# A change to a kernel

A Trainium2 kernel in raw Bass. Each change is traced through the code before it is run; then its result is given, and at the end why.

## The inputs

From the reference program:

~~~python
kernel_name = 'mk_xattn_ffn_d2_seqx_r8_df4a0a'
~~~

The reference program's inputs, by name, type and shape:

~~~text
x: float32 [64, 64, 128]
ctx_768: float32 [64, 64, 96]
mask_BxS_bf1: bool [64, 64]
mask_BxS2_bf1: bool [64, 64]
L0_xattn_Wq: float32 [128, 128]
L0_xattn_Wk: float32 [96, 128]
L0_xattn_Wv: float32 [96, 128]
L0_xattn_W_film_in: float32 [128, 256]
L0_xattn_b_film_in: float32 [256]
L0_xattn_W_film_out: float32 [128, 256]
L0_xattn_b_film_out: float32 [256]
L0_xattn_g_norm_in: float32 [128]
L0_xattn_b_norm_in: float32 [128]
L0_xattn_g_norm_out: float32 [128]
L0_xattn_b_norm_out: float32 [128]
L0_xattn_g_ffn: float32 [128]
L0_xattn_b_ffn: float32 [128]
L0_xattn_W1: float32 [128, 512]
L0_xattn_b1: float32 [512]
L0_xattn_W2: float32 [512, 128]
L0_xattn_b2: float32 [128]
L0_xattn_log_dt: float32 [128]
L0_xattn_A_re: float32 [128, 64]
L0_xattn_A_im: float32 [128, 64]
L0_xattn_C_re: float32 [128, 64]
L0_xattn_C_im: float32 [128, 64]
L0_xattn_D_skip: float32 [128]
L0_xattn_mod_gate: float32 []
L0_ffn_rw1: float32 [128, 512]
L0_ffn_rb1: float32 [512]
L0_ffn_rw2: float32 [512, 8]
L0_ffn_rb2: float32 [8]
L0_ffn_ew1: float32 [8, 128, 512]
L0_ffn_eb1: float32 [8, 512]
L0_ffn_ew2: float32 [8, 512, 128]
L0_ffn_eb2: float32 [8, 128]
L1_xattn_Wq: float32 [128, 128]
L1_xattn_bq: float32 [128]
L1_xattn_Wk: float32 [96, 128]
L1_xattn_bk: float32 [128]
L1_xattn_Wv: float32 [96, 128]
L1_xattn_bv: float32 [128]
L1_xattn_Wo: float32 [128, 128]
L1_xattn_bo: float32 [128]
L1_xattn_scale: float32 [1]
L1_ffn_Wg: float32 [8, 128]
L1_ffn_W1: float32 [8, 256, 128]
L1_ffn_b1: float32 [8, 256]
L1_ffn_A1: float32 [8, 16, 128]
L1_ffn_B1: float32 [8, 256, 16]
L1_ffn_W2: float32 [8, 128, 256]
L1_ffn_b2: float32 [8, 128]
L1_ffn_A2: float32 [8, 16, 256]
L1_ffn_B2: float32 [8, 128, 16]
L1_ffn_W3: float32 [8, 256, 128]
L1_ffn_b3: float32 [8, 256]
L1_ffn_A3: float32 [8, 16, 128]
L1_ffn_B3: float32 [8, 256, 16]
~~~

## The kernel

This version passes the check below. Parts that the changes do not touch are left out, as marked.

~~~python
from contextlib import ExitStack
import numpy as np
import concourse.bass as bass
from concourse import mybir
F32 = mybir.dt.float32
U8 = mybir.dt.uint8
I32 = mybir.dt.int32
U32 = mybir.dt.uint32
F32R = mybir.dt.float32r
ALU = mybir.AluOpType
ACT = mybir.ActivationFunctionType
AX = mybir.AxisListType
P = 128
B, T, D = 64, 64, 128
DC = 96
NT = B * T // P
TB = 4
NBLK = NT // TB
# ... lines 19 to 22 left out
HID = 512
NE = 8
CAP = 512
# ... lines 26 to 39 left out
class Steps:
    def __init__(self, eng, sem):
        self.eng, self.sem, self.n = eng, sem, 0
    def did(self, ins):
        ins.then_inc(self.sem, 1)
        self.n += 1
    def wait(self):
        self.eng.wait_ge(self.sem, self.n)
    def then(self, ins):
        self.did(ins)
        self.wait()
# ... lines 51 to 58 left out
class Marks:
    def __init__(self, eng, sem):
        self.eng, self.sem, self.n = eng, sem, 0
    def did(self, ins):
        ins.then_inc(self.sem, 1)
        self.n += 1
        return self.n
    def wait(self, n):
        self.eng.wait_ge(self.sem, n)
class Chip:
    def __init__(self, nc, ctx):
        self.nc, self.ctx = nc, ctx
        self.own, self.before = [], []
    def sb(self, name, shape, dt=F32, ctx=None):
        return (ctx or self.ctx).enter_context(self.nc.sbuf_tensor(name, shape, dt))
    def ps(self, name, shape, ctx, dt=F32):
        return ctx.enter_context(self.nc.psum_tensor(name, shape, dt))
    def sem(self, name):
        self.own.append(self.nc.alloc_semaphore(name=name))
        return self.own[-1]
# ... lines 79 to 83 left out
        self.own, self.before = [], self.own
# ... lines 85 to 103 left out
def after(eng, sem, n):
    if not isinstance(n, int) or n > 0:
        eng.wait_ge(sem, n)
def wide(ap, shape):
    return ap.to_broadcast(shape)
# ... lines 109 to 124 left out
class Fold:
    NC = HE // P
    DEPTH = 3
    def __init__(self, C, A, G, ctx):
        self.A, self.G = A, G
        NC = self.NC
        def sb(name, shape, n):
            return [C.sb(f"fold_{name}{j}", shape, ctx=ctx) for j in range(n)]
# ... lines 133 to 136 left out
        self.pst = C.ps("fold_pst", [P, 4, P], ctx)
# ... lines 138 to 145 left out
    def sync(self, sp):
        A, NC = self.A, self.NC
        def part(dst, src):
# ... lines 149 to 164 left out
        j, A = e % self.DEPTH, self.A
# ... lines 166 to 177 left out
    def product(self, pe, e):
        b, j, NC, ident = e % self.DEPTH, e % 2, self.NC, self.G.ident
# ... lines 180 to 203 left out
        G = self.G
# ... lines 205 to 208 left out
def setup(nc, C, A, G):
    with ExitStack() as ctx:
# ... lines 211 to 227 left out
        w2 = {"mv": C.sb("w_mv2", [P, NT, 2], ctx=ctx), "v": C.sb("w_v2", [P, NT], ctx=ctx), "a": w["a"], "rstd": G.rstd2, "half": G.half}
        w["half"] = G.half
        psv = C.ps("psv", [P, 512], ctx)
        pst = psv[:, 256:512]
# ... lines 232 to 238 left out
        with nc.Block() as block:
            @block.sync
            def _(sp):
# ... lines 242 to 252 left out
                for b2 in range(2):
                    src = bass.AP(m.tensor, b2 * T, [[0, T], [2 * T, NT], [1, T]])
                    sp.dma_start(mk8[T * b2:T * b2 + T, :, :], src).then_inc(s["masks"], 16)
                sp.dma_start(tm8[:], A["mask_BxS_bf1"].rearrange("(n b) t -> n (b t)", b=2)).then_inc(s["masks"], 16)
                loads = [(G.gin[:], A["L0_xattn_g_norm_in"].partition_broadcast(P)),
# ... lines 258 to 267 left out
            def _(pool):
# ... lines 269 to 282 left out
                step = Steps(pool, s["step"])
# ... lines 284 to 297 left out
                row = G.filmw[DC:DC + 1, :]
# ... lines 299 to 326 left out
            def _(act):
# ... lines 328 to 331 left out
                for name, (at, n) in VEC.items():
                    src = A[name]
                    if len(src.shape) == 1:
                        src = src.rearrange("(c p) -> c p", p=D)
                    else:
                        src = src.rearrange("e (c p) -> (e c) p", p=D)
# ... lines 338 to 368 left out
            def _(dve):
# ... lines 370 to 378 left out
                TT, TS = dve.tensor_tensor, dve.tensor_scalar
# ... lines 380 to 450 left out
def first_attention(nc, C, A, G):
    scale = 1.0 / float(np.sqrt(DH0).astype(np.float32))
    with ExitStack() as ctx:
# ... lines 454 to 456 left out
        xf, cf = two("xf", [D, P]), two("cf", [DC, P])
# ... lines 458 to 462 left out
        xn = C.sb("xn", [P, D], ctx=ctx)
# ... lines 464 to 474 left out
        with nc.Block() as block:
            @block.sync
            def _(sp):
                def rows(t):
# ... lines 479 to 565 left out
            def _(act):
                act.preload_act_table(ACT.Exp)
                copy = lambda out, in_: act.activation(out, in_, ACT.Copy)
                def slot(x):
# ... lines 570 to 582 left out
                    if qk.real():
# ... lines 584 to 587 left out
                        for h in range(H0):
                            rows = slice(DH0 * h, DH0 * h + DH0)
# ... lines 590 to 603 left out
            def _(dve):
# ... lines 605 to 625 left out
                def slot(x):
# ... lines 627 to 637 left out
                    if p.real():
                        own.wait(masked)
                        summed = own.did(dve.tensor_reduce(rs[p.j][:, 0, :], pr[p.j][:], AX.X, ALU.add))
# ... lines 641 to 659 left out
def toeplitz(G, sp, row, done):
    src = bass.AP(G.kd.tensor, T - row, [[0, 2], [P, D], [1, T]])
    whole = G.toe[:]
    pitch = whole.ap[0][0]
    dst = bass.AP(whole.tensor, whole.offset + row * pitch, [[T * pitch, 2], [T, D], [1, T]])
    sp.dma_start(dst, src).then_inc(done, 16)
def convolution(nc, C, A, G):
    CH = 16
    NG = D // CH
    with ExitStack() as ctx:
# ... lines 670 to 679 stand in the diff
                    pool.tensor_tensor(G.XT[:, :, ch], G.XT[:, :, ch], yn[g % 2][:], ALU.add).then_inc(s["y_sum"], 1)
                    pool.wait_ge(s["y_sum"], g + 1)
            @block.tensor
            def _(pe):
                for g in range(NG):
                    after(pe, s["y_film"], g - 3)
                    for c in range(CH):
                        for b2 in range(2):
                            rows = slice(T * b2, T * b2 + T)
                            mm = pe.matmul(psy[g % 4][rows, c, :], G.toe[rows, g * CH + c, :], G.XM[rows, :, g * CH + c],
                                           start=True, stop=True)
                    mm.then_inc(s["y"], 1)
            @block.vector
            def _(dve):
                for g in range(NG + 1):
                    if g < NG:
                        dve.wait_ge(s["y"], g + 1)
                        after(dve, s["y_shift"], g - 1)
                        dve.tensor_tensor(ym[g % 2][:], psy[g % 4][:].rearrange("p c b -> p b c"),
                                          G.FO[:, :, g * CH:g * CH + CH], ALU.mult).then_inc(s["y_film"], 1)
                    if g > 0:
                        q = g - 1
                        dve.wait_ge(s["y_film"], q + 1)
                        after(dve, s["y_sum"], q - 1)
                        dve.tensor_tensor(yn[q % 2][:], ym[q % 2][:], G.FO[:, :, D + q * CH:D + q * CH + CH],
                                          ALU.add).then_inc(s["y_shift"], 1)
def combine_rows(nc, C, G):
    with ExitStack() as ctx:
        ya = C.sb("comb_y", [P, 2, NT, D], ctx=ctx)
        xs = [C.sb(f"comb_xs{j}", [P, TB, D], ctx=ctx) for j in range(2)]
# ... lines 710 to 716 stand in the diff
            return slice(b * TB, (b + 1) * TB)
        with nc.Block() as block:
            @block.sync
            def _(sp):
                for b in range(NBLK):
                    for k in range(2):
                        sp.dma_start(ya[:, k, tiles(b), :], planes[:, k, tiles(b), :]).then_inc(fetched[b], 16)
            @block.gpsimd
            def _(pool):
# ... lines 726 to 732 stand in the diff
                        after(pool, s["xs"], b - 2)
                        inverse_root(pool, step, ln[(b - 1) % 2], s["root"])
            @block.vector
            def _(dve):
                step = Steps(dve, s["dve"])
                for b in range(NBLK + 1):
                    if b < NBLK:
                        x = G.X[:, tiles(b), :]
                        dve.wait_ge(s["pair"], b + 1)
                        dve.tensor_tensor(x, x, ya[:, 0, tiles(b), :], ALU.add).then_inc(s["sum"], 1)
                        dve.wait_ge(s["sum"], b + 1)
                        after(dve, s["xs"], b - 1)
                        block_statistics(dve, step, x, ln[b % 2]).then_inc(s["var"], 1)
                    if b > 0:
                        q = b - 1
                        dve.wait_ge(s["root"], q + 1)
                        after(dve, s["turned"], q - 1)
                        normalise_block(dve, xs[q % 2], G.X[:, tiles(q), :], ln[q % 2]).then_inc(s["xs"], 1)
            @block.tensor
            def _(pe):
                for b in range(NBLK):
                    pe.wait_ge(s["xs"], b + 1)
                    after(pe, s["turned_sb"], b - 1)
                    for k in range(TB):
                        mm = pe.transpose(pst[b % 2][:, k * P:(k + 1) * P], xs[b % 2][:, k, :], G.ident[:])
# ... lines 758 to 766 stand in the diff
        full = {n: C.sb(tag + n, [P, NT] + k, ctx=ctx) for n, k in (("st", [6]), ("mv", [2]), ("v", []), ("rstd", []))}
        def part(b, n=1):
            return {k: m[:, b * TB:(b + n) * TB] for k, m in full.items()} | {"half": G.half}
        HALF = NBLK // 2
        pst = [C.ps(f"{tag}pst{j}", [P, TB * P], ctx) for j in range(2)]
        s = {n: C.sem(tag + n) for n in ("var", "root", "xs", "turned", "turned_sb", "dve", "pool")}
        with nc.Block() as block:
            @block.gpsimd
            def _(pool):
                step = Steps(pool, s["pool"])
                for half in range(2):
                    pool.wait_ge(s["var"], (half + 1) * HALF)
                    inverse_root(pool, step, part(half * HALF, HALF), s["root"])
            @block.vector
            def _(dve):
                step = Steps(dve, s["dve"])
                for b in range(NBLK):
                    block_statistics(dve, step, G.X[:, b * TB:(b + 1) * TB, :], part(b)).then_inc(s["var"], 1)
                for b in range(NBLK):
                    dve.wait_ge(s["root"], b // HALF + 1)
                    after(dve, s["turned"], b - 1)
                    normalise_block(dve, xs[b % 2], G.X[:, b * TB:(b + 1) * TB, :], part(b)).then_inc(s["xs"], 1)
            @block.tensor
            def _(pe):
                for b in range(NBLK):
                    pe.wait_ge(s["xs"], b + 1)
                    after(pe, s["turned_sb"], b - 1)
                    for k in range(TB):
                        mm = pe.transpose(pst[b % 2][:, k * P:(k + 1) * P], xs[b % 2][:, k, :], G.ident[:])
                    mm.then_inc(s["turned"], 1)
            @block.scalar
            def _(act):
                act.preload_act_table(ACT.Copy)
                for b in range(NBLK):
                    act.wait_ge(s["turned"], b + 1)
                    act.activation(G.XF[:, b * TB * P:(b + 1) * TB * P], pst[b % 2][:], ACT.Copy).then_inc(s["turned_sb"], 1)
# ... lines 803 to 819 left out
def gate(dve, step, w):
# ... lines 821 to 823 left out
    step.then(dve.tensor_tensor(w["gate"], a[:], wide(w["p"][:, 0, :].unsqueeze(2), full), ALU.mult))
    step.then(dve.tensor_tensor(w["gate"], w["gate"], w["e"][:], ALU.add))
def routing_memory(C, ctx, tag, G):
    w = {"m": C.sb(tag + "m", [P, 2, NT], ctx=ctx), "e": C.sb(tag + "e", [P, NT, NE], ctx=ctx),
         "idx": C.sb(tag + "idx", [P, NT], ctx=ctx), "d": C.sb(tag + "d", [P, NT], ctx=ctx),
         "oh": [C.sb(tag + f"oh{k}", [P, NT, NE], ctx=ctx) for k in range(2)],
         "p": C.sb(tag + "p", [P, 2, NT], ctx=ctx), "gate": G.gate[:]}
    return w
def first_mlp_and_router(nc, C, A, G):
    gv, bv = VEC["L0_xattn_g_ffn"][0], VEC["L0_xattn_b_ffn"][0]
    b1, rb1 = VEC["L0_xattn_b1"][0], VEC["L0_ffn_rb1"][0]
    NH = HID // P
# ... lines 836 to 846 stand in the diff
        st = [{n: C.sb(f"mlp_ln{q}_{n}", sh, ctx=ctx) for n, sh in (("st", [P, TB, 6]), ("mv", [P, TB, 2]), ("v", [P, TB]),
               ("a", [P, TB]), ("rstd", [P, TB]))} | {"half": G.half} for q in range(3)]
        lg = C.sb("rt_lg", [P, NT, NE], ctx=ctx)
# ... lines 850 to 852 left out
        NS2, NI = NE * CAP // P, 2 * NT
        count_i, count = (C.sb("rt_count" + n, [P, P], dt=k, ctx=ctx) for n, k in (("_i", I32), ("", F32)))
        name_i, name = (C.sb("rt_name" + n, [P, NI], dt=k, ctx=ctx) for n, k in (("_i", I32), ("", F32)))
        spare_i, spare = (C.sb("rt_spare" + n, [P, NS2], dt=k, ctx=ctx) for n, k in (("_i", I32), ("", F32)))
        slot, high, low = (C.sb("rt_" + n, [P, NI], ctx=ctx) for n in ("slot", "high", "low"))
# ... lines 858 to 876 stand in the diff
            return 0 <= t < NBLK
# ... lines 878 to 891 stand in the diff
                    q = NI * D // 4
                    sp.dma_start(cleared[:, k * q:(k + 1) * q], zeros[:]).then_inc(s["cleared"], 16)
                rows = G.rows.rearrange("(p t) d -> p t d", p=P)
                for b in range(NBLK):
                    sp.wait_ge(s["xn"], b + 1)
                    sp.dma_start(rows[:, b * TB:(b + 1) * TB, :], G.XT[:, b * TB:(b + 1) * TB, :]).then_inc(s["rows"], 16)
                sp.wait_ge(s["cleared"], 4 * 16)
# ... lines 899 to 915 stand in the diff
                            pool.wait_ge(var[q], b + 1)
                            inverse_root(pool, step, st[q], root[q])
                    if blk(t + 2):
                        rows = slice((t + 2) * TB, (t + 3) * TB)
# ... lines 920 to 934 stand in the diff
                        pe.wait_ge(s["xs"], t + 2)
                        after(pe, s["xf"], t + 1)
                        after(pe, s["xf1"], t - 2)
                        for k in range(TB):
                            mm = pe.transpose(pst[:, k * P:(k + 1) * P], xs[j][:, k, :], G.ident[:])
                        mm.then_inc(s["turned"], 1)
                    if blk(t):
                        pe.wait_ge(s["xf"], t + 1)
                        for c in range(NH):
                            after(pe, r_sb[c], t - 2)
                            pe.matmul(psh[c][:], w1[:, c * P:(c + 1) * P], xf[t % 2][:], start=True, stop=True).then_inc(h_ps[c], 1)
# ... lines 946 to 960 left out
                    if blk(t):
                        after(pe, s["y_taken"], t - 1)
                        for c in range(NH):
                            pe.wait_ge(h_sb[c], t + 1)
                            for k in range(TB):
                                mm = pe.matmul(psy[t % 2][:, k, :], hs[t % 2][:, c, k * P:(k + 1) * P], w2[:, c, :],
                                               start=(c == 0 and k == 0), stop=(c == NH - 1), skip_group_check=True)
                        mm.then_inc(s["y"], 1)
                    if blk(t - 2):
                        b = t - 2
                        pe.wait_ge(s["xf1"], b + 1)
                        for c in range(NH):
                            after(pe, h_sb[c], min(t + 1, NBLK))
                            pe.matmul(psh[c][:], rw1[:, c * P:(c + 1) * P], xf1[b % 2][:], start=True, stop=True).then_inc(r_ps[c], 1)
# ... lines 975 to 981 stand in the diff
                pe.matmul(psl[:, 1, :, :], G.ones[:], run[1][:], start=False, stop=True).then_inc(s["pos"], 1)
                pe.wait_ge(s["named"], 1)
# ... lines 984 to 991 stand in the diff
                for t in range(-1, NBLK + 3):
                    if blk(t + 1):
                        act.wait_ge(s["turned"], t + 2)
                        act.activation(xf[(t + 1) % 2][:], pst[:], ACT.Identity, scale=G.vec[:, gv:gv + 1],
                                       bias=G.vec[:, bv:bv + 1]).then_inc(s["xf"], 1)
                    if blk(t):
                        for c in range(NH):
                            act.wait_ge(h_ps[c], t + 1)
                            act.activation(hs[t % 2][:, c, :], psh[c][:], ACT.Gelu, bias=G.vec[:, b1 + c:b1 + c + 1]).then_inc(h_sb[c], 1)
                    if blk(t - 3):
                        b = t - 3
                        act.wait_ge(s["logits"], b + 1)
                        act.activation(lgt[:, b * TB:(b + 1) * TB, :].rearrange("p k t -> p (k t)"), psg[:], ACT.Copy).then_inc(s["logits_sb"], 1)
                    if blk(t - 2):
                        b = t - 2
                        act.wait_ge(s["turned1"], b + 1)
                        act.activation(xf1[b % 2][:], pst[:], ACT.Identity).then_inc(s["xf1"], 1)
                        for c in range(NH):
                            act.wait_ge(r_ps[c], b + 1)
# ... lines 1011 to 1020 stand in the diff
                        x, xt = (m[:, last * TB:(last + 1) * TB, :] for m in (G.X, G.XT))
                        dve.wait_ge(root[2], last + 1)
                        normalise_block(dve, xt, x, st[2]).then_inc(s["xn"], 1)
                    if blk(t + 2):
                        b = t + 2
                        x = G.XT[:, b * TB:(b + 1) * TB, :]
                        after(dve, s["xs"], b)
                        block_statistics(dve, step, x, st[0]).then_inc(var[0], 1)
                    if blk(close):
                        xt = G.XT[:, close * TB:(close + 1) * TB, :]
                        dve.wait_ge(s["y"], close + 1)
                        dve.wait_ge(s["biased"], close + 1)
                        dve.tensor_tensor(xt, xt, psy[close % 2][:], ALU.add).then_inc(s["y_taken"], 1)
                        dve.wait_ge(s["y_taken"], close + 1)
# ... lines 1035 to 1052 left out
                dve.wait_ge(s["summed"], 1)
                step.then(dve.tensor_tensor(lg[:], psl[:, 0, :, :], wide(rb2[:].unsqueeze(1), [P, NT, NE]), ALU.add))
                two_largest(dve, step, C, G, lg[:], w, G.iota8)
                dve.sem_inc(s["d"], 1)
# ... lines 1057 to 1059 left out
                src, k = 0, 1
                while k < NT:
                    dve.tensor_copy(run[1 - src][:, 0:k, :], run[src][:, 0:k, :])
                    step.then(dve.tensor_tensor(run[1 - src][:, k:NT, :], run[src][:, k:NT, :], run[src][:, 0:NT - k, :], ALU.add))
                    src, k = 1 - src, 2 * k
                assert src == 1
# ... lines 1066 to 1072 stand in the diff
                step.then(TT(sel[:], psl[:, 1, :, :], wide(base[:].unsqueeze(1), [P, NT, NE]), ALU.add))
                step.then(TT(sel[:], sel[:], w["e"][:], ALU.mult))
                for k in range(2):
                    step.then(TT(lg[:], w["oh"][k][:], sel[:], ALU.mult))
                    step.then(dve.tensor_reduce(slot[:, k * NT:(k + 1) * NT], lg[:], AX.X, ALU.add))
                step.then(TS(high[:], slot[:], 1.0 / P, -64.5 / P, ALU.mult, ALU.add))
                step.then(TS(high[:], high[:], ROUND, None, ALU.add))
                step.then(TS(high[:], high[:], ROUND, None, ALU.subtract))
                step.did(dve.scalar_tensor_tensor(low[:], high[:], -float(P), slot[:], ALU.mult, ALU.add))
                TT(column[:], wide(count[:, 0:NS2].unsqueeze(1), [P, NI, NS2]), wide(high[:].unsqueeze(2), [P, NI, NS2]),
# ... lines 1083 to 1097 stand in the diff
                step.then(TT(home[:], home[:], names, ALU.add))
                step.did(dve.tensor_copy(G.source[:], source[:]))
                step.then(dve.tensor_copy(G.home[:], home[:]))
def prepare_biases(C, A, tag, name, ctx):
# ... lines 1102 to 1113 left out
def add_gated_biases(nc, C, G, tag, memory):
    with ExitStack() as ctx:
        gs, bd = memory
        gt = C.sb(tag + "gt", [P, NBLK, P], ctx=ctx)
        pst = [C.ps(f"{tag}pst{j}", [P, NBLK // 2, P], ctx) for j in range(2)]
        psy = [C.ps(f"{tag}psy{j}", [P, TB, D], ctx) for j in range(6)]
        s = {n: C.sem(tag + n) for n in ("gs", "turned", "turned_sb", "y", "x")}
        with nc.Block() as block:
            @block.tensor
            def _(pe):
                pe.wait_ge(s["gs"], 1)
                for half in range(2):
                    for k in range(NBLK // 2):
                        b = half * (NBLK // 2) + k
                        mm = pe.transpose(pst[half][:, k, :], gs[:, b, :, :].rearrange("p k e -> p (k e)"), G.ident[:])
                    mm.then_inc(s["turned"], 1)
                for b in range(NBLK):
                    pe.wait_ge(s["turned_sb"], b // (NBLK // 2) + 1)
                    after(pe, s["x"], b - len(psy) + 1)
                    pe.matmul(psy[b % len(psy)][:], gt[:, b, :], bd[:], start=True, stop=True).then_inc(s["y"], 1)
            @block.scalar
            def _(act):
                for half in range(2):
                    act.wait_ge(s["turned"], half + 1)
                    act.activation(gt[:, half * NBLK // 2:(half + 1) * NBLK // 2, :], pst[half][:], ACT.Copy).then_inc(s["turned_sb"], 1)
            @block.vector
            def _(dve):
                dve.tensor_copy(gs[:, :, :, 0:NE], G.gate[:].rearrange("p (b k) e -> p b k e", k=TB)).then_inc(s["gs"], 1)
                for b in range(NBLK):
                    dve.wait_ge(s["y"], b + 1)
                    rows = G.X[:, b * TB:(b + 1) * TB, :]
                    dve.tensor_tensor(rows, rows, psy[b % len(psy)][:], ALU.add).then_inc(s["x"], 1)
def first_experts(nc, C, A, G):
    eb1 = VEC["L0_ffn_eb1"][0]
    S = CAP // P
# ... lines 1149 to 1155 stand in the diff
        b2 = C.sb("ex_b2", [1, NE, D], ctx=ctx)
        psh = [C.ps(f"ex_psh{c}", [P, CAP], ctx) for c in range(4)]
        pst = C.ps("ex_pst", [P, CAP], ctx)
        psy = [C.ps(f"ex_psy{j}", [P, S, D], ctx) for j in range(2)]
        s = {n: C.sem("ex_" + n) for n in ("turned", "turned_sb", "y", "y_sb", "b2")}
# ... lines 1161 to 1167 stand in the diff
            def _(sp):
                for e in range(NE):
                    j = e % 2
                    if e >= 2:
                        sp.wait_ge(s["y"], e - 1)
                    sp.dma_start(w1[j][:], A["L0_ffn_ew1"][e]).then_inc(loaded[j], 16)
                    sp.dma_start(w2[j][:], A["L0_ffn_ew2"][e].rearrange("(c p) d -> p c d", p=P)).then_inc(loaded[j], 16)
                    if e == 0:
                        sp.dma_start(b2[:], A["L0_ffn_eb2"].rearrange("(a e) d -> a e d", a=1)).then_inc(s["b2"], 16)
# ... lines 1177 to 1206 stand in the diff
                    j = e % 2
                    pe.wait_ge(loaded[j], (e // 2 + 1) * 32)
                    pe.wait_ge(s["turned_sb"], e + 1)
                    for c in range(4):
                        after(pe, h_sb[c], e)
                        pe.matmul(psh[c][:], w1[j][:, c * P:(c + 1) * P], xt[j][:], start=True, stop=True).then_inc(h_ps[c], 1)
                    if e + 1 < NE:
                        turn(e + 1)
                    after(pe, s["y_sb"], e - 1)
                    pe.wait_ge(s["b2"], 16)
                    pe.matmul(psy[j][:], G.onesrow[:], wide(b2[:, e:e + 1, :], [1, S, D]), start=True, stop=False, skip_group_check=True)
# ... lines 1218 to 1224 left out
            def _(act):
                act.preload_act_table(ACT.Relu)
                for e in range(NE):
                    after(act, s["y"], e - 1)
                    for c in range(4):
                        act.wait_ge(h_ps[c], e + 1)
                        v = eb1 + 4 * e + c
                        act.activation(hs[e % 2][:, c, :], psh[c][:], ACT.Relu, bias=G.vec[:, v:v + 1]).then_inc(h_sb[c], 1)
            @block.vector
            def _(dve):
                def keep_rows(e):
# ... lines 1236 to 1245 stand in the diff
                    if e > 0:
                        keep_rows(e - 1)
                keep_rows(NE - 1)
def second_attention(nc, C, A, G):
# ... lines 1250 to 1252 left out
    with ExitStack() as ctx:
# ... lines 1254 to 1278 left out
        with nc.Block() as block:
            @block.sync
            def _(sp):
                for dst, name in ((wq, "Wq"), (wk, "Wk"), (wv, "Wv"), (wo, "Wo")):
                    sp.dma_start(dst[:], A["L1_xattn_" + name]).then_inc(s["weights"], 16)
                sp.dma_start(bo[:], A["L1_xattn_bo"].partition_broadcast(P)).then_inc(s["weights"], 16)
                sp.dma_start(sca[:], A["L1_xattn_scale"].partition_broadcast(P)).then_inc(s["weights"], 16)
            @block.gpsimd
            def _(pool):
                step = Steps(pool, s["pool"])
                step.then(pool.memset(m4[:], 1.0))
                for g in range(4):
                    rows = m4[32 * g:32 * g + 32, :]
# ... lines 1292 to 1300 left out
                def slot(x):
# ... lines 1302 to 1317 left out
                    if x.real():
                        if x.t == 0:
                            pool.wait_ge(s["const"], 1)
                        row = G.X[:, x.t, :]
# ... lines 1322 to 1325 left out
            def _(pe):
                pe.wait_ge(s["weights"], 96)
                pe.matmul(pso[:, 384:512], wide(G.vec[:, bvi:bvi + 1], [P, P]), wo[:], start=True, stop=True).then_inc(s["const_ps"], 1)
                def slot(x):
                    a, g, c, d = x.by(3), x.by(1), x.by(-1), x.by(-2)
                    if g.real():
# ... lines 1332 to 1334 left out
                        for half in range(2):
                            for b in range(2):
                                for h in range(2):
                                    rows = slice(64 * half + 32 * h, 64 * half + 32 * h + 32)
# ... lines 1339 to 1389 left out
            def _(act):
# ... lines 1391 to 1393 left out
                ident = ACT.Identity
# ... lines 1395 to 1428 left out
            def _(dve):
# ... lines 1430 to 1435 left out
                def slot(x):
# ... lines 1437 to 1463 left out
                    if d.real():
                        row = G.X[:, d.t, :]
# ... lines 1466 to 1473 left out
def second_router(nc, C, A, G, clear, load):
    with ExitStack() as ctx:
# ... lines 1476 to 1480 left out
        psl = C.ps("g1_psl", [P, NT, NE], ctx)
# ... lines 1482 to 1484 left out
            def _(sp):
                sp.dma_start(wg[:], A["L1_ffn_Wg"]).then_inc(s["wg"], 16)
                load(sp)
            @block.gpsimd
            def _(pool):
                clear(pool)
            @block.tensor
            def _(pe):
                pe.wait_ge(s["wg"], 16)
                pe.transpose(psw[:], wg[:], G.ident[0:NE, 0:NE]).then_inc(s["wg_ps"], 1)
                pe.wait_ge(s["wg_sb"], 1)
                for t in range(NT):
                    mm = pe.matmul(psl[:, t, :], G.XF[:, t * P:(t + 1) * P], wgt[:], start=True, stop=True)
                mm.then_inc(s["logits"], 1)
            @block.scalar
            def _(act):
                act.preload_act_table(ACT.Exp)
                act.wait_ge(s["wg_ps"], 1)
                act.activation(wgt[:], psw[:], ACT.Copy).then_inc(s["wg_sb"], 1)
                act.wait_ge(s["d"], 1)
                act.activation(w["d"][:], w["d"][:], ACT.Exp).then_inc(s["exp"], 1)
            @block.vector
            def _(dve):
                step = Steps(dve, s["dve"])
                dve.wait_ge(s["logits"], 1)
                step.then(dve.tensor_copy(lg[:], psl[:]))
                two_largest(dve, step, C, G, lg[:], w, G.iota8)
                dve.sem_inc(s["d"], 1)
                dve.wait_ge(s["exp"], 1)
                weigh(dve, step, w)
                gate(dve, step, w)
def second_experts(nc, C, A, G):
    b1i, b3i = VEC["L1_ffn_b1"][0], VEC["L1_ffn_b3"][0]
    NC = HE // P
    with ExitStack() as ctx:
# ... lines 1520 to 1525 left out
        psh = [[C.ps(f"e1_ps{m}{c}", [P, TB * P], ctx) for c in range(NC)] for m in (1, 3)]
        psy = [C.ps(f"e1_psy{j}", [P, TB, D], ctx) for j in range(2)]
# ... lines 1528 to 1531 left out
        with nc.Block() as block:
# ... lines 1533 to 1544 left out
            def _(sp):
                ov = G.out.rearrange("(n b) t d -> (b t) n d", b=2)
                for b in range(NBLK):
                    rows = slice(b * TB, (b + 1) * TB)
                    sp.wait_ge(s["y_sum"], (NE - 1) * NBLK + b + 1)
                    sp.dma_start(ov[:, rows, :], G.X[:, rows, :]).then_inc(s["stored"], 16)
                sp.wait_ge(s["stored"], NBLK * 16)
# ... lines 1552 to 1581 left out
            def _(act):
                act.preload_act_table(ACT.Silu)
                def slot(e, b, n, j):
                    for c in range(NC):
                        k = b1i + NC * e + c
                        act.wait_ge(h_ps[0][c], n + 1)
                        act.activation(sg[j][:, c, :], psh[0][c][:], ACT.Silu, bias=G.vec[:, k:k + 1]).then_inc(silu[c], 1)
                experts(act, slot)
            @block.gpsimd
            def _(pool):
                for b in range(NBLK):
                    t = slice(b * TB * P, (b + 1) * TB * P)
                    pool.wait_ge(s["x_high"], b + 1)
                    pool.tensor_tensor(XL[:, t], G.XF[:, t], XH[:, t].bitcast(F32), ALU.subtract).then_inc(s["x_low"], 1)
                for e in range(NE):
                    pool.wait_ge(s["w_high"], e + 1)
                    pool.tensor_tensor(wl[e % 2][:], G.w13[:, e, :, :, :], wh[e % 2][:].bitcast(F32), ALU.subtract).then_inc(s["w_low"], 1)
            @block.vector
            def _(dve):
                def cut(e):
                    dve.tensor_copy(wh[e % 2][:], G.w13[:, e, :, :, :]).then_inc(s["w_high"], 1)
                def take(e, b, n, j):
# ... lines 1604 to 1606 left out
                    for k in range(TB):
                        row = G.X[:, bass.ds(b * TB + k, 1), :].rearrange("p a d -> p (a d)")
# ... lines 1609 to 1630 left out
def program(nc, A, out, last=99):
    with ExitStack() as ctx:
        C, G = Chip(nc, ctx), Globals()
        G.kd = nc.dram_tensor("s4d_kernel", (D, P), F32, kind="Internal").ap()
        G.rows = nc.dram_tensor("rows", (B * T, D), F32, kind="Internal").ap()
        G.planes = nc.dram_tensor("planes", (1 + 2 * B * T + NE * CAP, D), F32, kind="Internal").ap()
        G.out = out
        G.X = C.sb("X", [P, NT, D])
        G.XT = C.sb("XT", [P, NT, D])
        G.ctxT = C.sb("ctxT", [DC, B * T])
        G.ident = C.sb("ident", [P, P])
        G.triu = C.sb("triu", [P, P])
        G.ones = C.sb("ones", [P, P])
        G.onesrow = C.sb("onesrow", [1, P])
        G.iota8 = C.sb("iota8", [P, NE])
        G.vec = C.sb("vec", [P, NVEC])
        G.tmask = C.sb("tmask", [P, NT])
        G.mg = C.sb("mg", [P, 1])
        G.dt = C.sb("dt", [P, 1])
        G.rstd2 = C.sb("rstd2", [P, NT])
# ... lines 1651 to 1656 stand in the diff
            G.pen = C.sb("pen", [P, NT, T], ctx=early)
            G.gin = C.sb("gin", [P, D], ctx=early)
            G.bin = C.sb("bin", [P, D], ctx=early)
# ... lines 1660 to 1670 left out
                convolution(nc, C, A, G)
                C.end_phase()
        with ExitStack() as late:
# ... lines 1674 to 1680 stand in the diff
            if last >= 6:
                first_experts(nc, C, A, G)
                C.end_phase()
# ... lines 1684 to 1714 left out
~~~

## The check

Each version is built for the chip and then run in the instruction-level simulator with its race detector on. The run must end, and the outputs must be finite and agree with the reference within bounds. A version can fail by a data race, a semaphore race, a deadlock, NaN or inf, wrong values, a read of memory that it has not written, or a refusal by the build. The simulator fills memory that was never written with NaN and refuses most reads of bytes that still belong to an earlier tile.

## Change 1, to the kernel above

~~~diff
--- before.py
+++ after.py
@@ -670,10 +670,24 @@
         psy = [C.ps(f"psy{j}", [P, CH, NT], ctx) for j in range(4)]
         ym = [C.sb(f"ym{j}", [P, NT, CH], ctx=ctx) for j in range(2)]
         yn = [C.sb(f"yn{j}", [P, NT, CH], ctx=ctx) for j in range(2)]
-        s = {n: C.sem("conv_" + n) for n in ("y", "y_film", "y_shift", "y_sum")}
+        s = {n: C.sem("conv_" + n) for n in ("y", "y_film", "y_shift", "y_sum", "padded", "weights")}
         with nc.Block() as block:
+            @block.sync
+            def _(sp):
+                sp.wait_ge(s["padded"], 1)
+                m = G.mlp
+                loads = ((m["w1"][:], A["L0_xattn_W1"]), (m["w2"][:], A["L0_xattn_W2"].rearrange("(c p) d -> p c d", p=P)),
+                         (m["b2"][:], A["L0_xattn_b2"].partition_broadcast(P)),
+                         (m["gout"][:], A["L0_xattn_g_norm_out"].partition_broadcast(P)),
+                         (m["bout"][:], A["L0_xattn_b_norm_out"].partition_broadcast(P)),
+                         (m["rw1"][:], A["L0_ffn_rw1"]), (m["rw2"][:, :, 0:NE], A["L0_ffn_rw2"].rearrange("(c p) e -> p c e", p=P)),
+                         (m["rb2"][:], A["L0_ffn_rb2"].partition_broadcast(P)))
+                for dst, src in loads:
+                    sp.dma_start(dst, src).then_inc(s["weights"], 16)
+                sp.wait_ge(s["weights"], 16 * len(loads))
             @block.gpsimd
             def _(pool):
+                pool.memset(G.mlp["rw2"][:], 0.0).then_inc(s["padded"], 1)
                 for g in range(NG):
                     ch = slice(g * CH, g * CH + CH)
                     pool.wait_ge(s["y_shift"], g + 1)
@@ -710,7 +724,7 @@
         ln = [{n: C.sb(f"comb_{n}{j}", [P, TB] + k, ctx=ctx) for n, k in (("st", [6]), ("mv", [2]), ("v", []), ("rstd", []))} | {"half": G.half}
               for j in range(2)]
         pst = [C.ps(f"comb_pst{j}", [P, TB * P], ctx) for j in range(2)]
-        s = {n: C.sem("comb_" + n) for n in ("pair", "sum", "var", "root", "xs", "turned", "turned_sb", "dve", "pool")}
+        s = {n: C.sem("comb_" + n) for n in ("scaled", "pair", "sum", "var", "root", "xs", "turned", "turned_sb", "dve", "pool")}
         fetched = [C.sem(f"comb_fetched{b}") for b in range(NBLK)]
         planes = G.planes[1:1 + 2 * B * T, :].rearrange("(k p t) d -> p k t d", k=2, p=P)
         def tiles(b):
@@ -726,7 +740,7 @@
                 step = Steps(pool, s["pool"])
                 for b in range(NBLK + 1):
                     if b < NBLK:
-                        pool.wait_ge(fetched[b], 2 * 16)
+                        pool.wait_ge(s["scaled"], b + 1)
                         pool.tensor_tensor(ya[:, 0, tiles(b), :], ya[:, 0, tiles(b), :], ya[:, 1, tiles(b), :], ALU.add).then_inc(s["pair"], 1)
                     if b > 0:
                         pool.wait_ge(s["var"], b)
@@ -758,9 +772,17 @@
                     mm.then_inc(s["turned"], 1)
             @block.scalar
             def _(act):
-                for b in range(NBLK):
-                    act.wait_ge(s["turned"], b + 1)
-                    act.activation(G.XF[:, b * TB * P:(b + 1) * TB * P], pst[b % 2][:], ACT.Copy).then_inc(s["turned_sb"], 1)
+                for b in range(NBLK + 2):
+                    if b < NBLK:
+                        act.wait_ge(fetched[b], 2 * 16)
+                        for k in range(2):
+                            for t in range(b * TB, (b + 1) * TB):
+                                m = act.activation(ya[:, k, t, :], ya[:, k, t, :], ACT.Copy, scale=G.prob[:, k, t:t + 1])
+                        m.then_inc(s["scaled"], 1)
+                    if b >= 2:
+                        q = b - 2
+                        act.wait_ge(s["turned"], q + 1)
+                        act.activation(G.XF[:, q * TB * P:(q + 1) * TB * P], pst[q % 2][:], ACT.Copy).then_inc(s["turned_sb"], 1)
 def turn_rows(nc, C, G, tag):
     with ExitStack() as ctx:
         xs = [C.sb(f"{tag}xs{j}", [P, TB, D], ctx=ctx) for j in range(2)]
@@ -836,11 +858,9 @@
     with ExitStack() as ctx:
         def two(name, shape):
             return [C.sb(f"{name}{j}", shape, ctx=ctx) for j in range(2)]
-        w1, rw1 = C.sb("w1", [D, HID], ctx=ctx), C.sb("rw1", [D, HID], ctx=ctx)
-        w2, rw2 = C.sb("w2", [P, NH, D], ctx=ctx), C.sb("rw2", [P, NH, 32], ctx=ctx)
-        pick = C.sb("rt_pick", [P, NE], ctx=ctx)
+        w1, rw1, w2, rw2, b2, gout, bout, rb2 = (G.mlp[n] for n in ("w1", "rw1", "w2", "rw2", "b2", "gout", "bout", "rb2"))
+        pick = C.sb("rt_pick", [P, 32], ctx=ctx)
         lgt = G.XF[:].rearrange("p (n t) -> p n t", t=P)
-        b2, gout, bout, rb2 = (C.sb(n, [P, k], ctx=ctx) for n, k in (("b2", D), ("gout", D), ("bout", D), ("rb2", NE)))
         xs, xf, xf1 = two("mlp_xs", [P, TB, D]), two("mlp_xf", [D, TB * P]), two("rt_xf", [D, TB * P])
         hs, rs = two("mlp_hs", [P, NH, TB * P]), two("rt_rs", [P, NH, TB * P])
         nb = C.sb("mlp_nb", [P, TB, D], ctx=ctx)
@@ -858,19 +878,20 @@
         column = C.sb("rt_column", [P, NI, NS2], ctx=ctx)
         second, vacant, source, home = (C.sb("rt_" + n, [P, NS2], ctx=ctx) for n in ("second", "vacant", "source", "home"))
         zeros = C.sb("rt_zeros", [P, NI * D // 4], ctx=ctx)
-        w = routing_memory(C, ctx, "rt_", G)
-        given = G.XF[:].rearrange("p (i q s) -> p i q s", q=2, s=NS2)
+        w = routing_memory(C, ctx, "rt_", G) | {"p": G.prob}
+        given = G.XF[:].rearrange("p (q i s) -> p q i s", q=2, s=NS2)[:, 0]
+        part = C.sb("rt_part", [P, P], ctx=ctx)
         row = [m[:].rearrange("p c n -> p (c n)").rearrange("p (i r) -> p i r", r=P) for m in (*hs, *rs)]
         pst = C.ps("mlp_pst", [P, TB * P], ctx)
         psh = [C.ps(f"mlp_psh{c}", [P, TB * P], ctx) for c in range(NH)]
         psy = [C.ps(f"mlp_psy{j}", [P, TB, D], ctx) for j in range(2)]
         psg = C.ps("rt_psg", [P, TB * P], ctx)
         psl = psh[0][:].rearrange("p (a n e) -> p a n e", a=2, n=NT)
-        pstab = psh[1][:, 0:2 * NS2].rearrange("p (q s) -> p q s", q=2)
+        pstab = psh[1][:, 0:NS2]
         s = {n: C.sem("mlp_" + n) for n in (
-            "weights", "xs", "turned", "xf", "y", "y_taken", "biased", "xn", "turned1", "xf1", "logits", "logits_sb", "summed", "pick", "padded",
+            "xs", "turned", "xf", "y", "y_taken", "biased", "xn", "turned1", "xf1", "logits", "logits_sb", "summed", "pick",
             "d", "exp", "sel", "pos", "dve", "pool", "counts", "zeros", "cleared", "rows",
-            "column", "weights01", "named", "weighed", "row", "table")}
+            "column", "named", "row", "parts", "parts_sb", "table")}
         var, root = ([C.sem(f"mlp_{n}{q}") for q in range(3)] for n in ("var", "root"))
         h_ps, h_sb, r_ps, r_sb = ([C.sem(f"mlp_{n}{c}") for c in range(NH)] for n in ("h_ps", "h_sb", "r_ps", "r_sb"))
         def blk(t):
@@ -878,14 +899,6 @@
         with nc.Block() as block:
             @block.sync
             def _(sp):
-                sp.wait_ge(s["padded"], 1)
-                for dst, src in ((w1[:], A["L0_xattn_W1"]), (w2[:], A["L0_xattn_W2"].rearrange("(c p) d -> p c d", p=P)),
-                                 (b2[:], A["L0_xattn_b2"].partition_broadcast(P)),
-                                 (gout[:], A["L0_xattn_g_norm_out"].partition_broadcast(P)),
-                                 (bout[:], A["L0_xattn_b_norm_out"].partition_broadcast(P)),
-                                 (rw1[:], A["L0_ffn_rw1"]), (rw2[:, :, 0:NE], A["L0_ffn_rw2"].rearrange("(c p) e -> p c e", p=P)),
-                                 (rb2[:], A["L0_ffn_rb2"].partition_broadcast(P))):
-                    sp.dma_start(dst, src).then_inc(s["weights"], 16)
                 sp.wait_ge(s["zeros"], 1)
                 cleared = G.planes[1:1 + 2 * B * T, :].rearrange("(p r) d -> p (r d)", p=P)
                 for k in range(4):
@@ -899,17 +912,15 @@
                 sp.wait_ge(s["rows"], NBLK * 16)
             @block.gpsimd
             def _(pool):
-                pool.memset(rw2[:], 0.0).then_inc(s["padded"], 1)
                 step = Steps(pool, s["pool"])
-                step.then(pool.tensor_tensor(pick[:], G.ident[:, 0:NE], G.ident[:, 32:32 + NE], ALU.add))
+                step.then(pool.tensor_tensor(pick[:], G.ident[:, 0:32], G.ident[:, 32:64], ALU.add))
                 for c in range(2, NH):
-                    step.then(pool.tensor_tensor(pick[:], pick[:], G.ident[:, 32 * c:32 * c + NE], ALU.add))
+                    step.then(pool.tensor_tensor(pick[:], pick[:], G.ident[:, 32 * c:32 * c + 32], ALU.add))
                 pool.sem_inc(s["pick"], 1)
                 pool.iota(count_i[:], pattern=[[1, P]], base=0, channel_multiplier=0).then_inc(s["counts"], 1)
                 pool.iota(name_i[:], pattern=[[B * T, 2], [1, NT]], base=1, channel_multiplier=NT).then_inc(s["counts"], 1)
                 pool.iota(spare_i[:], pattern=[[P, NS2]], base=1 + 2 * B * T, channel_multiplier=1).then_inc(s["counts"], 1)
                 pool.memset(zeros[:], 0.0).then_inc(s["zeros"], 1)
-                pool.wait_ge(s["weights"], 8 * 16)
                 for t in range(-2, NBLK + 1):
                     for q, b in ((0, t + 2), (1, t - 1), (2, t - 1)):
                         if blk(b):
@@ -920,15 +931,8 @@
                         pool.wait_ge(s["xs"], t + 3)
                         pool.tensor_tensor(G.XT[:, rows, :], G.XT[:, rows, :], wide(b2[:].unsqueeze(1), [P, TB, D]), ALU.add)
                         pool.tensor_tensor(G.X[:, rows, :], G.X[:, rows, :], wide(bout[:].unsqueeze(1), [P, TB, D]), ALU.add).then_inc(s["biased"], 1)
-                pool.wait_ge(s["weights01"], 1)
-                pool.wait_ge(s["column"], 1)
-                step.did(pool.tensor_tensor(given[:, :, 0, :], column[:], wide(name[:].unsqueeze(2), [P, NI, NS2]), ALU.mult))
-                step.did(pool.tensor_tensor(given[:, :, 1, :], column[:], wide(w["p"][:].rearrange("p k n -> p (k n)").unsqueeze(2), [P, NI, NS2]), ALU.mult))
-                step.wait()
-                pool.sem_inc(s["named"], 1)
             @block.tensor
             def _(pe):
-                pe.wait_ge(s["weights"], 8 * 16)
                 for t in range(-1, NBLK + 3):
                     if blk(t + 1):
                         j = (t + 1) % 2
@@ -975,7 +979,7 @@
                 pe.wait_ge(s["pick"], 1)
                 pe.wait_ge(s["logits_sb"], NBLK)
                 for t in range(NT):
-                    mm = pe.matmul(psl[:, 0, t, :], lgt[:, t, :], pick[:], start=True, stop=True)
+                    mm = pe.matmul(psl[:, 0, t, :], lgt[:, t, :], pick[:, 0:NE], start=True, stop=True)
                 mm.then_inc(s["summed"], 1)
                 pe.wait_ge(s["sel"], 1)
                 pe.matmul(psl[:, 1, :, :], G.triu[:], sel[:], start=True, stop=False)
@@ -984,8 +988,12 @@
                 for i in range(NI):
                     if i % (NI // 4) == 0:
                         pe.wait_ge(s["row"], i // (NI // 4) + 1)
-                    mm = pe.matmul(pstab, row[i // (NI // 4)][:, i % (NI // 4), :], given[:, i, :, :], start=i == 0, stop=i == NI - 1)
-                mm.then_inc(s["table"], 1)
+                    g = 32 * (i % 4)
+                    mm = pe.matmul(psg[g:g + 32, 0:P], given[:, i, :], row[i // (NI // 4)][:, i % (NI // 4), :],
+                                   start=i < 4, stop=i >= NI - 4, skip_group_check=True)
+                mm.then_inc(s["parts"], 1)
+                pe.wait_ge(s["parts_sb"], 1)
+                pe.matmul(pstab, part[:], pick[:], start=True, stop=True).then_inc(s["table"], 1)
             @block.scalar
             def _(act):
                 act.preload_act_table(ACT.Gelu)
@@ -1011,10 +1019,11 @@
                             act.activation(rs[b % 2][:, c, :], psh[c][:], ACT.Relu, bias=G.vec[:, rb1 + c:rb1 + c + 1]).then_inc(r_sb[c], 1)
                 act.wait_ge(s["d"], 1)
                 act.activation(w["d"][:], w["d"][:], ACT.Exp).then_inc(s["exp"], 1)
+                act.wait_ge(s["parts"], 1)
+                act.activation(part[:], psg[:, 0:P], ACT.Copy).then_inc(s["parts_sb"], 1)
             @block.vector
             def _(dve):
                 step = Steps(dve, s["dve"])
-                dve.wait_ge(s["weights"], 8 * 16)
                 for t in range(-2, NBLK + 2):
                     close, last = t - 1, t - 2
                     if blk(last):
@@ -1066,7 +1075,6 @@
                 dve.sem_inc(s["sel"], 1)
                 dve.wait_ge(s["exp"], 1)
                 weigh(dve, step, w)
-                dve.sem_inc(s["weights01"], 1)
                 TS, TT = dve.tensor_scalar, dve.tensor_tensor
                 dve.wait_ge(s["pos"], 1)
                 step.did(TS(w["e"][:], psl[:, 1, :, :], float(CAP), None, ALU.is_lt))
@@ -1083,15 +1091,16 @@
                    ALU.is_equal).then_inc(s["column"], 1)
                 step.wait()
                 step.then(TS(low[:], low[:], -1.0, None, ALU.add))
+                dve.wait_ge(s["column"], 1)
+                TT(given, column[:], wide(name[:].unsqueeze(2), [P, NI, NS2]), ALU.mult).then_inc(s["named"], 1)
                 n = NI // 4
                 for q in range(4):
                     TT(row[q], wide(count[:].unsqueeze(1), [P, n, P]), wide(low[:, q * n:(q + 1) * n].unsqueeze(2), [P, n, P]),
                        ALU.is_equal).then_inc(s["row"], 1)
-                names = pstab[:, 0, :]
+                names = pstab
                 dve.wait_ge(s["table"], 1)
                 step.did(TS(second[:], names, float(B * T) + 0.5, None, ALU.is_gt))
-                step.did(TS(vacant[:], names, 0.5, None, ALU.is_lt))
-                step.then(dve.tensor_copy(G.weight[:], pstab[:, 1, :]))
+                step.then(TS(vacant[:], names, 0.5, None, ALU.is_lt))
                 step.did(dve.scalar_tensor_tensor(source[:], second[:], -float(B * T), names, ALU.mult, ALU.add))
                 step.then(TT(home[:], vacant[:], spare[:], ALU.mult))
                 step.did(TS(source[:], source[:], -1.0, 0.0, ALU.add, ALU.max))
@@ -1149,7 +1158,8 @@
     with ExitStack() as ctx:
         w1 = [C.sb(f"ew1{j}", [D, HID], ctx=ctx) for j in range(2)]
         w2 = [C.sb(f"ew2{j}", [P, 4, D], ctx=ctx) for j in range(2)]
-        xr = [C.sb(f"ex_rows{j}", [P, S, D], ctx=ctx) for j in range(2)]
+        AHEAD = 4
+        xr = [C.sb(f"ex_rows{j}", [P, S, D], ctx=ctx) for j in range(AHEAD)]
         xt = [C.sb(f"ex_turned{j}", [D, CAP], ctx=ctx) for j in range(2)]
         hs = [C.sb(f"ex_hs{j}", [P, 4, CAP], ctx=ctx) for j in range(2)]
         ys = [C.sb(f"ex_ys{j}", [P, S, D], ctx=ctx) for j in range(2)]
@@ -1161,7 +1171,7 @@
         h_ps = [C.sem(f"ex_h_ps{c}") for c in range(4)]
         h_sb = [C.sem(f"ex_h_sb{c}") for c in range(4)]
         loaded = [C.sem(f"ex_weights{j}") for j in range(2)]
-        rows = [C.sem(f"ex_rows_loaded{j}") for j in range(2)]
+        rows = [C.sem(f"ex_rows_loaded{j}") for j in range(AHEAD)]
         kept = [C.sem(f"ex_kept{j}") for j in range(2)]
         with nc.Block() as block:
             @block.sync
@@ -1177,30 +1187,30 @@
             @block.gpsimd
             def _(pool):
                 def fetch(e):
-                    after(pool, s["turned"], e - 1)
+                    after(pool, s["turned"], e - AHEAD + 1)
                     for k in range(S):
-                        pool.indirect_dma_start(xr[e % 2][:, k, :], None, G.rows,
+                        pool.indirect_dma_start(xr[e % AHEAD][:, k, :], None, G.rows,
                                                 bass.IndirectOffsetOnAxis(ap=G.source[:, S * e + k:S * e + k + 1], axis=0)
-                                                ).then_inc(rows[e % 2], 16)
-                fetch(0)
-                fetch(1)
+                                                ).then_inc(rows[e % AHEAD], 16)
+                for e in range(AHEAD):
+                    fetch(e)
                 for e in range(NE):
                     j = e % 2
-                    if e + 2 < NE:
-                        fetch(e + 2)
                     pool.wait_ge(s["y_sb"], e + 1)
                     for k in range(S):
                         pool.indirect_dma_start(G.planes, bass.IndirectOffsetOnAxis(ap=G.home[:, S * e + k:S * e + k + 1], axis=0),
                                                 ys[j][:, k, :], None).then_inc(kept[j], 16)
+                    if e + AHEAD < NE:
+                        fetch(e + AHEAD)
                 for j in range(2):
                     pool.wait_ge(kept[j], NE // 2 * S * 16)
             @block.tensor
             def _(pe):
                 def turn(e):
-                    pe.wait_ge(rows[e % 2], (e // 2 + 1) * S * 16)
+                    pe.wait_ge(rows[e % AHEAD], (e // AHEAD + 1) * S * 16)
                     after(pe, s["turned_sb"], e)
                     for k in range(S):
-                        mm = pe.transpose(pst[:, k * P:(k + 1) * P], xr[e % 2][:, k, :], G.ident[:])
+                        mm = pe.transpose(pst[:, k * P:(k + 1) * P], xr[e % AHEAD][:, k, :], G.ident[:])
                     mm.then_inc(s["turned"], 1)
                 turn(0)
                 for e in range(NE):
@@ -1236,10 +1246,7 @@
                     j = e % 2
                     dve.wait_ge(s["y"], e + 1)
                     after(dve, kept[j], e // 2 * S * 16)
-                    for k in range(S):
-                        n = S * e + k
-                        m = dve.tensor_scalar(ys[j][:, k, :], psy[j][:, k, :], G.weight[:, n:n + 1], None, ALU.mult)
-                    m.then_inc(s["y_sb"], 1)
+                    dve.tensor_copy(ys[j][:], psy[j][:]).then_inc(s["y_sb"], 1)
                 for e in range(NE):
                     dve.wait_ge(s["turned"], e + 1)
                     dve.tensor_copy(xt[e % 2][:], pst[:]).then_inc(s["turned_sb"], 1)
@@ -1651,6 +1658,8 @@
         G.half = C.sb("minus_half", [P, NT])
         G.w13 = C.sb("w13_folded", [D, NE, 2, HE // P, P])
         G.w2 = C.sb("w2_folded", [P, NE, HE // P, D])
+        G.mlp = {n: C.sb("mlp_" + n, k) for n, k in (("w1", [D, HID]), ("rw1", [D, HID]), ("w2", [P, HID // P, D]),
+                 ("rw2", [P, HID // P, 32]), ("b2", [P, D]), ("gout", [P, D]), ("bout", [P, D]), ("rb2", [P, NE]))}
         with ExitStack() as early:
             G.XM = C.sb("XM", [P, NT, D], ctx=early)
             G.FO = C.sb("FO", [P, NT, 256], ctx=early)
@@ -1674,7 +1683,7 @@
             G.XF = C.sb("XF", [D, B * T], ctx=late)
             G.gate = C.sb("gate", [P, NT, NE], ctx=late)
             G.source, G.home = (C.sb(n, [P, NE * CAP // P], dt=U32, ctx=late) for n in ("slot_source", "slot_home"))
-            G.weight = C.sb("slot_weight", [P, NE * CAP // P], ctx=late)
+            G.prob = C.sb("prob", [P, 2, NT], ctx=late)
             if last >= 3:
                 first_mlp_and_router(nc, C, A, G)
                 C.end_phase()
~~~

### Trace

**Step 1. The hunks.**
- `convolution`: new sync block with eight loads into `G.mlp` on `weights`; Pool memset of `rw2` with `padded`.
- `combine_rows`: Act scales `ya` in place by `G.prob` and raises `scaled`; Pool waits on `scaled` in place of `fetched`; the Act loop is lagged by two.
- `first_mlp_and_router`: weights come from `G.mlp`; `pick` is `[P, 32]`; `w["p"]` is `G.prob`; `given` is half of `XF`; new `part`; `pstab` is 32 columns; semaphores `parts`, `parts_sb` added, `weights`, `padded`, `weights01`, `weighed` dropped.
- Same phase: loads and waits removed; `given` is made on Vector; the table is summed in four column groups of `psg`, then folded by a matmul with `pick`.
- `first_experts`: `xr` and `rows` have four slots; fetch moved after the scatter; `ys` is a plain copy.
- `program`: `G.mlp` is allocated outermost; `G.prob` replaces `G.weight`.

**Step 2. Early weights.** Pool runs `pool.memset(G.mlp["rw2"][:], 0.0).then_inc(s["padded"], 1)`, and sync waits `padded` 1 before the DMA into `rw2[:, :, 0:NE]`, so the two writes are ordered. Eight DMAs add 128 and `sp.wait_ge(s["weights"], 16 * len(loads))` asks for exactly 128. A shared semaphore hides partial completion only below the full total; the DMA page of the Trainium skill calls the full count the proof that all data landed. The block ends after that, so Pool, PE and Vector in the MLP need no `weights` wait. No other convolution instruction names `G.mlp`. The removed `padded` wait has its memset removed with it. Sync's next wait in the MLP, `zeros`, is still raised by Pool.

**Step 3. Space.** `G.mlp` costs 2048·3 + 512·4 + 32 = 8224 bytes per partition in every phase. The experts add 4096. In the MLP phase most of the growth replaces local tiles. The early phase holds `XM` 16 KiB, `FO` 32 KiB and more, with scratch in omitted lines, so the total cannot be formed. A small risk stays.

**Step 4. Pick and fold.** `NS2` = 8·512/128 = 32, `NI` = 64. `pick` sums ident columns 0:32, 32:64, 64:96, 96:128, so `pick[p, s]` = 1 where p % 32 = s. Each Pool addition is followed by `step.then`, then `sem_inc(pick)`. The logits sum uses `pick[:, 0:NE]`, which equals the old tile.

For i = 0, g = 0: stationary `given[:, 0, :]` is [128, 32], moving `row[0][:, 0, :]` is [128, 128], output `psg[0:32, 0:128]`. i = 3 goes to partitions 96:128; i = 37 to g = 32 with `row[2]` index 5; i = 63 to g = 96 with `row[3]` index 15. The output is [s, r] per group. The fold gives out[r, s] = sum over p of `part[p, r]·pick[p, s]`, shape [128, 32], the old layout of the names.

**Step 5. Does one group's start clear another's sums?** `start=i < 4` fires once in each of four quadrants. The PSUM page of the Trainium skill gives the zero region as bank × quadrants written, and groups in different quadrants as independent. Each group then adds 15 more. All use K = 128, hence one row tile, and start partitions 0/32/64/96 are legal column tiles. All 128 partitions of `psg[:, 0:P]` are written, so the Act copy meets no unwritten value.

**Step 6. PSUM reuse.** The last prior reader of `psg` is Act's logits copy; PE has `pe.wait_ge(s["logits_sb"], NBLK)` before. Act reads after `parts`, PE reads `part` after `parts_sb`, and Vector reads `pstab` after `table`. The increment sits on the last matmul, and matmuls complete in program order. `psh[1]` was read last by Act's Relu, which the router's consumers of `rs`, and so the final logits, had to follow. That deciding consumer is in omitted lines, but `pstab` already stood in this bank at this point.

**Step 7. `given` on Vector.** The rearrange has 2·64·32 = 4096 elements; `[:, 0]` gives [P, 64, 32] over `XF` columns 0:2048. These overlap `lgt`, read by PE for `summed`; Vector has `dve.wait_ge(s["summed"], 1)` much earlier. `column` is complete by `dve.wait_ge(s["column"], 1)`. Who writes `name`? Pool writes only `name_i`; Pool's and Act's printed code contains no conversion, so it must lie in omitted Vector lines, and several `step` waits stand between. The `weights01` wait went with its only user. PE waits `named` 1, then `row` 1..4; Vector issues `named` before the rows, needing nothing from PE between. No cycle.

**Step 8. Tail of the router.** `second` by `did`, `vacant` by `then`: the wait covers both. Then `source` reads `second` and `names`, `home` reads `vacant`. The order holds without the weight copy. Names reach 8192, each multiplied by 0 or 1, exact in fp32. Act's wait on `parts` comes after its `exp`, which Vector needs first, so it blocks nobody.

**Step 9. Weights moved to combine.** `name` is 1 + k·4096 + 32p + n, and `home` equals it for a filled slot. `planes` is read as `(k p t) d -> p k t d`, so `ya[p, k, t]` is that row and `G.prob[:, k, t:t + 1]` is its weight. A dropped pair has a zero-cleared plane row, and zero times a finite weight stays zero. Vacant slots write spare rows beyond 8192, which combine does not read. `G.prob` lives in `late`, beside the `XF` that combine uses, and `weigh` fills it through `w["p"]`.

**Step 10. Combine's order.** Act b = 0: `fetched[0]` ≥ 32, eight activations, `scaled` 1 on the last; ScalarE is strict FIFO. Pool adds after `scaled` b + 1. Act b = 2 raises `scaled` 3, then waits `turned` 1. That needs `xs` 1, from Vector's b = 1, which needs `pair` 2, hence `scaled` 2: already raised. At b = 7, `turned` 6 needs `scaled` 7. Trips 8 and 9 drain q = 6 and 7. No deadlock. The scale operand is a [P, 1] SBUF pointer, a form ACTIVATE takes.

**Step 11. Experts.** Fetch 0..3 fill four slots unguarded. Fetch(4) waits `turned` ≥ 1, after expert 0's transpose, and that transpose waited `rows[0]` ≥ 64; its second wait is 128, so no increments mix. Fetch(7) waits 4. Can PE starve? `turn(4)` in trip 3 needs fetch(4), issued after `y_sb` 1, which needs only expert 0 and expert 1's transpose. Vector's `tensor_copy` into `ys[j]` waits `kept[j]`: 64 for e = 2, 192 for e = 6, each matching the scatters issued. The copy covers [P, 4, 128], the same elements as the four old multiplies.

**Step 12. Weighing.** No fault was found. The riskiest new access is the four-way accumulation in `psg`, closed by `start=i < 4` on separate quadrants and by the `parts` / `parts_sb` pair. What stays open is the early-phase space total and the omitted `name` conversion. The forecast is a pass.

Verdict before the run: it passes the check (chance of passing: 84 in 100).

### Result

The version passed the check. It also gave the right result on a Trainium2 chip.

## Why change 1 passed

A near version read memory that it had not written, or went out of bounds:

~~~text
RuntimeError: Attempt to read data for sbuf tensor b2 (id: 120) accessed memory that's potentially conflicting with
  - FO (line 73, 
~~~

From that version to this one:

~~~diff
--- before.py
+++ after.py
@@ -862,5 +862,4 @@
         pick = C.sb("rt_pick", [P, 32], ctx=ctx)
         lgt = G.XF[:].rearrange("p (n t) -> p n t", t=P)
-        b2, gout, bout, rb2 = (C.sb(n, [P, k], ctx=ctx) for n, k in (("b2", D), ("gout", D), ("bout", D), ("rb2", NE)))
         xs, xf, xf1 = two("mlp_xs", [P, TB, D]), two("mlp_xf", [D, TB * P]), two("rt_xf", [D, TB * P])
         hs, rs = two("mlp_hs", [P, NH, TB * P]), two("rt_rs", [P, NH, TB * P])
~~~

The easiest place to break was the move of the weight tiles. `convolution` loads `m["b2"][:]`, `m["gout"][:]`, `m["bout"][:]` and `m["rb2"][:]`, and the MLP phase no longer loads anything. So every name read there must be bound to the tile that was loaded. One line does this: `w1, rw1, w2, rw2, b2, gout, bout, rb2 = (G.mlp[n] for n in ...)`. `G.mlp` is allocated outside both `early` and `late`, so its bytes stay owned across the phases. `sp.wait_ge(s["weights"], 16 * len(loads))` holds the sync engine in the convolution block until all eight loads have landed.

The near version still had `b2, gout, bout, rb2 = (C.sb(n, [P, k], ctx=ctx) ...)` below that binding. It rebound four names to new tiles that no instruction writes. The message names `b2`, the unprefixed tile, and `FO`, an early-phase tile whose bytes it had taken. The likely read is Pool's `wide(b2[:].unsqueeze(1), [P, TB, D])`; the message does not name the instruction. Removing the line leaves the loaded tiles in force.

The rule, that for most reads a tile must be written under its own name before it is read, comes from the check and the message. In the earlier kernel the same `C.sb` line was safe, because the MLP's own sync block loaded those tiles. The near version on a chip: not run.

The trace in hindsight. The forecast was right. Step 2 came closest: it established that all eight loads finish and that `G.mlp` is untouched meanwhile, and step 1 noted that the weights come from `G.mlp`. The gap is that no step asked whether a later local allocation rebinds `b2`, `gout`, `bout` or `rb2`, which is exactly how the near version failed. Step 3 left the early-phase space total open, and the build settles that it fits. Steps 7 and 12 left the conversion from `name_i` to `name` in omitted lines, and the passing run settles that it exists. Step 6 rested partly on omitted lines for the last use of `psh[1]`. Step 12 ranked the `psg` accumulation as riskiest, not the rebinding.

To carry over. When loads move to an earlier phase and into longer-lived tiles, follow each consumer's Python name to its last binding before use, and check that no leftover allocation of the same name replaces the loaded tile.
